# A change to a kernel

A Trainium2 kernel in raw Bass. Each change is traced through the code before it is run; then its result is given, and at the end why.

## The inputs

From the reference program:

~~~python
kernel_name = 'mk_lm_tower_d1_tok_ids256_r4_a9478b'
~~~

The reference program's inputs, by name, type and shape:

~~~text
x: int32 [128, 128]
L0_tok_emb_table: float32 [25001, 64]
L0_tok_geo_table: float32 [25001, 64]
L0_tok_visit_table: float32 [25001, 24]
L0_tok_w_item: float32 [64, 64]
L0_tok_b_item: float32 [64]
L0_tok_w_geo: float32 [64, 64]
L0_tok_b_geo: float32 [64]
L0_tok_w_visit: float32 [24, 64]
L0_tok_b_visit: float32 [64]
L0_tok_w_fuse: float32 [192, 64]
L0_tok_b_fuse: float32 [64]
L0_tok_ln_gamma: float32 [64]
L0_tok_ln_beta: float32 [64]
L0_attn_Wq: float32 [64, 64]
L0_attn_bq: float32 [64]
L0_attn_Wk: float32 [64, 64]
L0_attn_bk: float32 [64]
L0_attn_Wv: float32 [64, 64]
L0_attn_bv: float32 [64]
L0_attn_Wo: float32 [64, 64]
L0_attn_bo: float32 [64]
L0_ffn_attention_mask: float32 [8, 1, 1, 1024]
L0_ffn_wr: float32 [64, 1]
L0_ffn_br: float32 [1]
L0_ffn_w1: float32 [64, 256]
L0_ffn_b1: float32 [256]
L0_ffn_w2: float32 [256, 64]
L0_ffn_b2: float32 [64]
~~~

## The kernel

This version passes the check below. Parts that the changes do not touch are left out, as marked.

~~~python
from contextlib import ExitStack
import concourse.bass as bass
from concourse import mybir
F32 = mybir.dt.float32
F32R = mybir.dt.float32r
BF16 = mybir.dt.bfloat16
I32 = mybir.dt.int32
ALU = mybir.AluOpType
ACT = mybir.ActivationFunctionType
AX = mybir.AxisListType.X
P = 128
D = 64
VD = 24
FEAT = 2 * D + VD
HEADS = 4
HD = D // HEADS
VC = 32
HID = 4 * D
GB = 4
NG = P // GB
GT = GB * P
ROW = P // HEADS
KEEP = P // 2 - 1
LN_EPS = 1e-5
SCALE = HD ** -0.5
LOWEST = -3.0e38
FIRST = 4
TAIL = P - GB * 4
PARTS = ((0, TAIL), (TAIL, P))
DVE_SUMS = ((0, 16), (16, 8), (24, 16), (40, 8), (48, 8), (56, 8), (TAIL, 8), (P - GB, GB))
POOL_SUMS = ((64, 8), (72, 8), (80, 8), (88, 8), (96, 8), (104, 8), (TAIL + 8, 4))
ACT_SCALES = (2, 5)
STORES = "DPDDPDDPPPDPDPD"
SPLIT_ROUNDS = 4
_COLS = [
    ("w_q", P), ("w_k", P), ("w_v", P), ("w_1", HID),
    ("w_ig", P), ("w_vi", 2 * P), ("w_fe", P), ("w_fo", P), ("w_fv", P), ("w_2", 2 * D),
    ("w_o", D), ("ident", P),
    ("gamma", D), ("beta", D), ("bv", D), ("b2", D), ("wr", D), ("br", 1),
    ("b_ig", 1), ("b_vi", 1), ("b_fu", 1), ("b_q", 1), ("b_k", 1), ("b_1", 2),
]
COL, _at = {}, 0
for _n, _c in _COLS:
    COL[_n] = (_at, _at + _c)
    _at += _c
PACKED = _at
def build(nc, ids, table, packed, out):
    with ExitStack() as ctx:
        def sb(name, shape, dt=F32):
            return ctx.enter_context(nc.sbuf_tensor(name, shape, dt))
        def sem(name):
            return ctx.enter_context(nc.semaphore(name))
# ... lines 53 to 56 left out
        ident = w["ident"]
        ident_bf = sb("ident_bf", [P, P], BF16)
        ones = sb("ones", [P, P])
        g_tenth = sb("g_tenth", [P, D])
# ... lines 61 to 64 left out
        R = sb("R", [P, P, D])
        Y = sb("Y", [P, P, D])
        W = sb("W", [P, P])
        idx = [sb(f"idx{p}", [P, GB], I32) for p in range(2)]
        G = [sb(f"G{p}", [P, GB, FEAT]) for p in range(2)]
# ... lines 70 to 76 left out
        mv1, mv2, mv3 = (sb(f"mv{n}", [P, GB, 2]) for n in (1, 2, 3))
        ve1, ve2, ve3 = (sb(f"ve{n}", [P, GB]) for n in (1, 2, 3))
        rs1, rs2, rs3 = (sb(f"rs{n}", [P, GB]) for n in (1, 2, 3))
        rm1 = sb("rm1", [P, GB])
        minus_half = sb("minus_half", [P, GB])
        t1 = sb("t1", [P, GB, D])
        u = sb("u", [P, GB, D])
        u0 = sb("u0", [P, GB, D])
        x2 = sb("x2", [P, GB, D])
        x2t = sb("x2t", [P, 2 * P])
        q_s = [sb(f"q_s{p}", [P, GT]) for p in range(2)]
        k_s = [sb(f"k_s{p}", [P, GT]) for p in range(2)]
        V = [sb(f"V{p}", [P, GB, HEADS, VC]) for p in range(2)]
# ... lines 90 to 93 left out
        rsum = sb("rsum", [P, GB, HEADS])
        o = sb("o", [P, GB, P], BF16)
        o_t = sb("o_t", [P, GT], BF16)
        x3 = sb("x3", [P, GB, D])
        x3t = sb("x3t", [P, 2 * P])
        xw = sb("xw", [P, GB, D])
        hid = sb("hid", [P, 2, GT])
        wt_rank = sb("wt_rank", [P, P])
        left = sb("left", [P, P])
        top = sb("top", [P, 8])
        over = sb("over", [P, P])
# ... lines 105 to 109 left out
        psum = ctx.enter_context(nc.psum_tensor("psum", [P, 8, 512], F32))
        bank = [psum[:, n, :] for n in range(8)]
# ... lines 112 to 117 left out
        S = {n: sem(n) for n in (
            "idx_ready", "gv_ready", "gt_ready", "vt_ready", "gt_out", "vt_out", "ig_ready",
            "vi_ready",
            "cat_ready", "catv_ready", "fu_ready", "fused_ready", "ft_ready",
            "st1_ready", "mv1_ready", "ve1_ready", "rs1_ready", "rm1_ready", "t1_ready",
            "u0_ready", "u_ready", "h1_ready", "st2_ready", "mv2_ready",
            "ve2_ready", "rs2_ready", "x2_ready",
            "xt_ready", "x2t_ready", "q_ready", "k_ready", "v_ready",
            "qs_ready", "ks_ready", "v_out",
            "s_ready", "max_ready", "mt_ready", "max_t_ready", "max_row_in", "st_ready",
            "prob_ready", "pv_ready", "pvt_out", "pb_ready", "rsum_ready", "o_ready", "ot_ready", "o_t_ready", "wo_ready",
            "h2_ready", "st3_ready", "mv3_ready", "ve3_ready", "rs3_ready", "x3_ready",
            "xw_ready", "w_ready", "r_ready", "x3t_ready", "x3t_out", "f1_ready",
            "hid_ready", "f2_ready", "y_ready",
        )}
        wT_ready, vector_step, coefT_ready, cT_ready, coef_ready = (
            sem(n) for n in ("wT_ready", "vector_step", "coefT_ready", "cT_ready", "coef_ready"))
# ... lines 135 to 138 left out
        passed = sem("passed")
        def wait(eng, name, per, g, k=None, alone=False):
            k = per if k is None else k
            if type(g) is int:
                if g < 0:
                    return
                if g >= NG:
                    g, k = NG - 1, per
            eng.wait_ge(S[name], g * per + k)
            if alone and type(g) is not int:
                eng.sem_inc(passed, 1)
        def ends(eng, name, per, g, k=None, alone=False):
            if type(g) is int:
                wait(eng, name, per, g, k, alone)
        def on(g):
            return type(g) is not int or 0 <= g < NG
        def of(tile, g):
            return tile[:, bass.ds(g * GB, GB)]
        def pipeline(eng, step, ahead=2):
            turns = (NG - ahead - FIRST) // 2
            for i in range(-2, FIRST):
                step(i, i % 2, i // 2)
            with eng.Fori(0, turns) as t:
                for odd in range(2):
                    step(t * 2 + (FIRST + odd), odd, t + FIRST // 2)
            for i in range(FIRST + 2 * turns, NG + 2):
                step(i, i % 2, i // 2)
        def late(i):
            return type(i) is int and i >= NG
        def ffn_bank(d):
            return 1 if late(d + 1) else 6
        Q_BANKS, K_BANKS = (3, 4), (1, 2)
        def two_banks(banks, part=0):
            first, last = banks
            return psum[:, first:last + 1, part * 2 * P:(part + 1) * 2 * P]
        def by_row(tile):
            return tile.rearrange("p (r n) -> p r n", r=2)
        def slot(s):
            at = s % 2 * 2 + s // 2
            return slice(at * P, (at + 1) * P), at
        def wo_bank(e):
            return bank[3] if late(e + 1) else bank[6]
        block = ctx.enter_context(nc.Block())
        @block.sync
        def _(sp):
            sp.dma_start(ids_sb[:, :], ids).then_inc(ids_in, 16)
            sp.dma_start(wt[:, :], packed).then_inc(consts_in, 16)
            sp.wait_ge(zeros_ready, 3)
            def step(i, odd, half):
                c = i
                if on(c):
                    wait(sp, "max_t_ready", 1, c)
                    sp.dma_start(q_s[odd][HD:P:ROW, :].rearrange("h (b q) -> h b q", b=GB),
                                 max_t[:, :]).then_inc(S["max_row_in"], 16)
            pipeline(sp, step)
            def store(first, count):
                sp.dma_start(out[first:first + count, :, :].rearrange("b t d -> t b d"),
                             R[:, first:first + count, :]).then_inc(stored, 16)
            n_dve = n_pool = 0
            for who in STORES:
                if who == "D":
                    sp.wait_ge(summed, n_dve + 1)
                    store(*DVE_SUMS[n_dve])
                    n_dve += 1
                else:
                    sp.wait_ge(pool_summed, n_pool + 1)
                    store(*POOL_SUMS[n_pool])
                    n_pool += 1
            sp.wait_ge(stored, 16 * len(STORES))
        @block.gpsimd
        def _(pool):
            def fetch(g, par):
                wait(pool, "idx_ready", 1, g, alone=True)
                wait(pool, "gt_ready", 1, g - 2, alone=True)
                wait(pool, "gv_ready", 1, g - 2, alone=True)
                wait(pool, "u_ready", 1, g - 2, alone=True)
                for b in range(GB):
                    pool.indirect_dma_start(
                        G[par][:, b, :], None, table,
                        bass.IndirectOffsetOnAxis(ap=idx[par][:, b:b + 1], axis=0),
                    ).then_inc(gathered[par], 16)
            def rstd(ve, rs, src, dst, g):
                wait(pool, src, 1, g, alone=True)
                pool.tensor_tensor(rs[:, :], ve[:, :], minus_half[:, :], ALU.pow
                                   ).then_inc(S[dst], 1)
            def base(g, par):
                wait(pool, "h1_ready", 1, g - 1, alone=True)
                pool.tensor_tensor(
                    u0[:, :, :], of(valid, g).unsqueeze(2).to_broadcast([P, GB, D]),
                    b_tenth[:, :].unsqueeze(1).to_broadcast([P, GB, D]), ALU.mult
                ).then_inc(S["u0_ready"], 1)
                wait(pool, "u0_ready", 1, g, alone=True)
                pool.tensor_tensor(u[:, :, :], u0[:, :, :], G[par][:, :, 0:D], ALU.add
                                   ).then_inc(S["u_ready"], 1)
            def visit(g, par, g_half):
                pool.wait_ge(gathered[par], g_half * 64 + 64)
                wait(pool, "vt_ready", 1, g - 1, alone=True)
                pool.tensor_copy(gv[:, :, :], G[par][:, :, 2 * D:FEAT]).then_inc(S["gv_ready"], 1)
# ... lines 237 to 250 left out
            def add_routed(n):
                first, count = POOL_SUMS[n]
                part = slice(first, first + count)
                pool.tensor_tensor(Y[:, part, :], Y[:, part, :],
                                   coef[:, part].unsqueeze(2).to_broadcast([P, count, D]),
                                   ALU.mult).then_inc(pool_scaled, 1)
                pool.wait_ge(pool_scaled, n + 1)
                pool.tensor_tensor(R[:, part, :], R[:, part, :], Y[:, part, :], ALU.add
                                   ).then_inc(pool_summed, 1)
            def step(i, odd, half):
                a, d, nxt = i + 2, i - 2, i + 3
                if on(d):
                    rstd(ve3, rs3, "ve3_ready", "rs3_ready", d)
                if on(nxt):
                    fetch(nxt, 1 - odd)
                if on(a):
                    rstd(ve1, rs1, "ve1_ready", "rs1_ready", a)
                if on(d):
                    wait(pool, "x3_ready", 1, d, alone=True)
                    wait(pool, "w_ready", 1, d - 1, alone=True)
                    pool.tensor_tensor(xw[:, :, :], x3[:, :, :],
                                       w["wr"].unsqueeze(1).to_broadcast([P, GB, D]), ALU.mult
                                       ).then_inc(S["xw_ready"], 1)
                    pool.tensor_tensor(of(R, d), of(R, d), x3[:, :, :], ALU.add
                                       ).then_inc(S["r_ready"], 1)
                if on(nxt):
                    visit(nxt, 1 - odd, half + 1 + odd)
                    base(nxt, 1 - odd)
                if on(a):
                    rstd(ve2, rs2, "ve2_ready", "rs2_ready", a)
                if type(i) is int and i >= NG - 1:
                    pool.wait_ge(coef_ready, 1)
                    wait(pool, "y_ready", 1, TAIL // GB - 1)
                    last = len(POOL_SUMS) - 1
                    for n in (range(2, last) if i > NG else (i - NG + 1,)):
                        add_routed(n)
# ... lines 287 to 291 left out
        def _(act):
            def scale_routed(n):
                act.wait_ge(coef_ready, 1)
                wait(act, "y_ready", 1, TAIL // GB - 1)
                first, count = DVE_SUMS[n]
                for q in range(first, first + count):
                    last = act.activation(Y[:, q, :], Y[:, q, :], ACT.Copy, scale=coef[:, q:q + 1])
                last.then_inc(act_scaled, 1)
            act.wait_ge(consts_ready, 1)
            act.wait_ge(zeros_ready, 3)
            def attention_out(e):
                wait(act, "ot_ready", 1, e)
                ends(act, "wo_ready", 1, e - 1)
                act.activation(o_t[:, :], bank[5][:, 0:GT // 2].bitcast(BF16), ACT.Copy
                               ).then_inc(S["o_t_ready"], 1)
            def step(i, odd, half):
                a, b, c, e, d = i + 2, i + 1, i, i - 1, i - 2
                if on(a):
                    wait(act, "gt_ready", 1, a)
                    act.activation(ig_in[:, :], bank[4][:, :], ACT.Copy).then_inc(S["gt_out"], 1)
                    wait(act, "vt_ready", 1, a)
                    act.activation(vi_in[0:GB * VD, :], bank[5][0:GB * VD, 0:P], ACT.Copy
# ... lines 314 to 333 left out
                if on(c):
                    wait(act, "mt_ready", 1, c)
                    ends(act, "max_row_in", 16, c - 1)
                    act.activation(max_t[:, :], bank[0][0:GB * HEADS, 0:P], ACT.Copy
                                   ).then_inc(S["max_t_ready"], 1)
                if on(b):
                    wait(act, "q_ready", 2, b)
                    ends(act, "st_ready", HEADS, b - 2)
                    act.activation(by_row(q_s[1 - odd][:, :]), two_banks(Q_BANKS),
                                   ACT.Identity, bias=w["b_q"]).then_inc(S["qs_ready"], 1)
                if late(i):
                    scale_routed(ACT_SCALES[i - NG])
                if on(d):
                    wait(act, "x3t_ready", 1, d)
                    act.activation(x3t[:, :], bank[ffn_bank(d) + 1][:, 0:2 * P], ACT.Copy
                                   ).then_inc(S["x3t_out"], 1)
                if on(e) and late(i):
                    attention_out(e)
                if on(d):
                    ends(act, "f2_ready", 1, d - 1)
                    for m in range(2):
                        wait(act, "f1_ready", 4, d)
                        act.activation(by_row(hid[:, m, :]), two_banks((ffn_bank(d), ffn_bank(d) + 1), m),
                                       ACT.Gelu_apprx_tanh, bias=w["b_1"][:, m:m + 1]
                                       ).then_inc(S["hid_ready"], 1)
                for h in range(HEADS):
                    if on(c):
                        ends(act, "pv_ready", 1, c - 1)
                        wait(act, "st_ready", HEADS, c, h + 1)
                        act.activation(prob[:, :, h, :],
                                       bank[h].rearrange("p (b q) -> p b q", b=GB),
                                       ACT.Exp, scale=SCALE).then_inc(S["prob_ready"], 1)
                    if h == 0 and on(e) and not late(i):
                        attention_out(e)
            pipeline(act, step)
        @block.vector
        def _(dve):
            dve.wait_ge(ids_in, 16)
            dve.tensor_scalar(idx_all[:, :], ids_sb[:, :], 0, 25000, ALU.max, ALU.min
# ... lines 373 to 375 left out
            dve.wait_ge(ids_ready, 2)
            dve.tensor_copy(idx[0][:, :], of(idx_all, 0)).then_inc(S["idx_ready"], 1)
            dve.memset(ones[:, :], 1.0)
            dve.wait_ge(consts_in, 16)
            dve.tensor_copy(wo_part[:, 0, :], w["w_o"])
            dve.tensor_copy(ident_bf[:, :], ident)
            dve.tensor_scalar(g_tenth[:, :], w["gamma"], 0.1, None, ALU.mult)
            dve.tensor_scalar(b_tenth[:, :], w["beta"], 0.1, None, ALU.mult
                              ).then_inc(vector_step, 1)
# ... lines 385 to 397 left out
            def stats(src, st, done, g):
                for b in range(GB):
                    last = dve.bn_stats(st[:, b, :], src(b))
                last.then_inc(S[done], 1)
            def moments(st, mv, ve, st_done, mv_done, ve_done, g):
                wait(dve, st_done, 1, g, alone=True)
                for b in range(GB):
                    last = dve.bn_aggr(mv[:, b, :], st[:, b, :])
                last.then_inc(S[mv_done], 1)
                wait(dve, mv_done, 1, g)
                dve.tensor_scalar(ve[:, :], mv[:, :, 1], LN_EPS, None, ALU.add
                                  ).then_inc(S[ve_done], 1)
            def normalize(dst, src, mv, rs, done, g):
                for b in range(GB):
                    last = dve.tensor_scalar(dst[:, b, :], src(b), mv[:, b, 0:1], rs[:, b:b + 1],
                                             ALU.subtract, ALU.mult)
                last.then_inc(S[done], 1)
            def kept(g):
                return lambda s: R[:, bass.ds(g * GB + s, 1), :].rearrange("p b d -> p (b d)")
            ft = bank[5][:, 0:GB * D].rearrange("p (b d) -> p b d", b=GB)
            n = [setup_steps]
            def done(ins):
                n[0] += 1
                ins.then_inc(vector_step, 1)
                dve.wait_ge(vector_step, n[0])
            def take_weights(part):
                rows = slice(0, PARTS[part][1] - PARTS[part][0])
                dve.wait_ge(wT_ready, part + 1)
                done(dve.tensor_scalar(wt_rank[rows, :], bank[4 * (1 - part)][rows, 0:P],
                                       w["br"][rows, :], None, ALU.add))
            def rounds(part, r0, r1):
                rows = slice(0, PARTS[part][1] - PARTS[part][0])
                for r in range(r0, r1):
                    src = left if r else wt_rank
                    done(dve.max(top[rows, :], src[rows, :]))
                    done(dve.match_replace(left[rows, :], top[rows, :], src[rows, :], LOWEST))
# ... lines 434 to 449 left out
            def take_coef(part):
                dve.wait_ge(cT_ready, part + 1)
                first, end = PARTS[part]
                dve.tensor_copy(coef[:, first:end], bank[4][:, 0:end - first]
                                ).then_inc(coef_ready, 1)
                dve.wait_ge(coef_ready, part + 1)
            def add_routed(n):
                first, count = DVE_SUMS[n]
                part = slice(first, first + count)
                if n in ACT_SCALES:
                    dve.wait_ge(act_scaled, ACT_SCALES.index(n) + 1)
                else:
                    dve.tensor_tensor(Y[:, part, :], Y[:, part, :],
                                      coef[:, part].unsqueeze(2).to_broadcast([P, count, D]),
                                      ALU.mult).then_inc(scaled, 1)
                    dve.wait_ge(scaled, n + 1 - sum(m < n for m in ACT_SCALES))
                dve.tensor_tensor(R[:, part, :], R[:, part, :], Y[:, part, :], ALU.add
                                  ).then_inc(summed, 1)
            def ffn_out(d):
                wait(dve, "f2_ready", 1, d)
                dve.tensor_tensor(
                    of(Y, d), bank[ffn_bank(d) + 1][:, 0:GB * D].rearrange("p (b d) -> p b d", b=GB),
                    w["b2"].unsqueeze(1).to_broadcast([P, GB, D]), ALU.add
                ).then_inc(S["y_ready"], 1)
            def maxima(c, heads):
                for h in heads:
                    wait(dve, "s_ready", HEADS, c, h + 1)
                    dve.tensor_reduce(neg_max[:, GB * h:GB * h + GB],
                                      bank[h].rearrange("p (b k) -> p b k", b=GB),
                                      AX, ALU.max, negate=True).then_inc(S["max_ready"], 1)
            def step(i, odd, half):
# ... lines 481 to 484 left out
                if on(d):
                    wait(dve, "wo_ready", 1, d)
                    dve.tensor_tensor(of(R, d), of(R, d),
                                      wo_bank(d)[:, 0:GB * D].rearrange("p (b d) -> p b d", b=GB),
                                      ALU.add).then_inc(S["h2_ready"], 1)
                if on(b):
                    moments(st2, mv2, ve2, "st2_ready", "mv2_ready", "ve2_ready", b)
                if on(d):
                    wait(dve, "h2_ready", 1, d, alone=True)
                    stats(kept(d), st3, "st3_ready", d)
                if on(c):
                    maxima(c, (0,))
                if on(d):
                    moments(st3, mv3, ve3, "st3_ready", "mv3_ready", "ve3_ready", d)
                if on(c):
                    maxima(c, (1,))
                if type(i) is int and i == NG - 2:
                    take_weights(0)
                if on(b):
                    wait(dve, "rs2_ready", 1, b)
                    ends(dve, "xt_ready", 1, b - 1)
                    normalize(x2, kept(b), mv2, rs2, "x2_ready", b)
                if on(c):
                    maxima(c, (2, 3))
                if late(i):
                    add_routed(1 if i == NG else 4)
                if on(d):
                    wait(dve, "rs3_ready", 1, d)
                    ends(dve, "r_ready", 1, d - 1)
                    ends(dve, "x3t_ready", 1, d - 1)
                    normalize(x3, kept(d), mv3, rs3, "x3_ready", d)
                if on(e):
                    pv = bank[5][:, :].rearrange("p (b h d) -> p b h d", b=GB, h=HEADS)
                    wait(dve, "pb_ready", 1, e)
# ... lines 519 to 525 left out
                if on(b):
                    wait(dve, "k_ready", 2, b)
                    ends(dve, "st_ready", HEADS, b - 2)
                    dve.tensor_scalar(by_row(k_s[1 - odd][:, :]), two_banks(K_BANKS), w["b_k"],
                                      None, ALU.add).then_inc(S["ks_ready"], 1)
                if on(a):
                    wait(dve, "ft_ready", 1, a, alone=True)
                    stats(lambda s: ft[:, s, :], st1, "st1_ready", a)
                if on(a):
                    moments(st1, mv1, ve1, "st1_ready", "mv1_ready", "ve1_ready", a)
                    for s in range(GB):
                        last = dve.scalar_tensor_tensor(t1[:, s, :], ft[:, s, :], mv1[:, s, 0:1],
                                                        g_tenth[:, :], ALU.subtract, ALU.mult)
                    last.then_inc(S["t1_ready"], 1)
                if on(b):
                    wait(dve, "v_ready", 1, b)
                    ends(dve, "pv_ready", 1, b - 2)
                    dve.tensor_tensor(
                        V[1 - odd][:, :, :, 0:HD],
                        bank[4][:, 0:GB * D].rearrange("p (b h d) -> p b h d", b=GB, h=HEADS),
                        w["bv"].rearrange("p (h d) -> p h d", h=HEADS).unsqueeze(1).to_broadcast(
                            [P, GB, HEADS, HD]), ALU.add).then_inc(S["v_out"], 1)
                if on(a):
                    wait(dve, "t1_ready", 1, a, alone=True)
                    ends(dve, "u_ready", 1, a)
                    wait(dve, "rs1_ready", 1, a, alone=True)
                    dve.tensor_tensor(rm1[:, :], rs1[:, :], of(valid, a), ALU.mult
                                      ).then_inc(S["rm1_ready"], 1)
                    wait(dve, "rm1_ready", 1, a, alone=True)
                    for s in range(GB):
                        last = dve.scalar_tensor_tensor(kept(a)(s), t1[:, s, :], rm1[:, s:s + 1],
                                                        u[:, s, :], ALU.mult, ALU.add)
                    last.then_inc(S["h1_ready"], 1)
                if on(a):
                    wait(dve, "h1_ready", 1, a, alone=True)
                    stats(kept(a), st2, "st2_ready", a)
                if on(d):
# ... lines 563 to 588 left out
            ffn_out(NG - 1)
            wait(dve, "y_ready", 1, NG - 1)
            add_routed(7)
        @block.tensor
        def _(pe):
            pe.wait_ge(consts_ready, 1)
            pe.wait_ge(zeros_ready, 3)
            mm = nc.tensor.matmul
            def attention_t(e):
                ends(pe, "o_ready", 1, e)
                wait(pe, "t1_ready", 1, e + 3)
                for s in range(GB):
                    last = mm(bank[5][:, s * P // 2:(s + 1) * P // 2].bitcast(BF16),
                              o[:, s, :], ident_bf[:, :], start=True, stop=True,
                              is_transpose=True)
                last.then_inc(S["ot_ready"], 1)
            def project(e):
                wait(pe, "o_t_ready", 1, e)
                if late(e + 1):
                    ends(pe, "prob_ready", GB, e)
                else:
                    ends(pe, "hid_ready", 2, e - 1)
                for s in range(GB):
                    for n in range(3):
                        last = mm(wo_bank(e)[:, s * D:(s + 1) * D],
                                  o_t[0:D + 1, s * P:(s + 1) * P], wo_part[0:D + 1, n, :],
                                  start=(n == 0), stop=(n == 2))
                last.then_inc(S["wo_ready"], 1)
            def ffn_second(d):
                wait(pe, "hid_ready", 2, d)
                for s in range(GB):
                    for m in range(2):
                        last = mm(bank[ffn_bank(d) + 1][:, s * D:(s + 1) * D],
                                  hid[:, m, slot(s)[0]], w["w_2"][:, m * D:(m + 1) * D],
                                  start=(m == 0), stop=(m == 1))
                last.then_inc(S["f2_ready"], 1)
            def weights_t(part):
                first, end = PARTS[part]
                wait(pe, "w_ready", 1, end // GB - 1)
                wait(pe, "v_out", 1, NG - 2 + part)
                mm(bank[4 * (1 - part)][0:end - first, 0:P], W[:, first:end], ident,
                   start=True, stop=True, is_transpose=True).then_inc(wT_ready, 1)
            def coefficients(part):
                rows = slice(0, PARTS[part][1] - PARTS[part][0])
                pe.wait_ge(coefT_ready, part + 1)
                mm(bank[4][:, rows], coef_t[rows, :], ident[rows, rows],
                   start=True, stop=True, is_transpose=True).then_inc(cT_ready, 1)
            def values(odd):
                for s in range(GB):
                    for h in range(HEADS):
                        last = mm(bank[5][h * VC:(h + 1) * VC, s * P:(s + 1) * P],
                                  V[1 - odd][:, s, h, :], prob[:, slot(s)[1], h, :],
                                  start=True, stop=True, tile_position=(0, h * VC))
                last.then_inc(S["pv_ready"], 1)
            def values_back(e):
                wait(pe, "pvt_out", 1, e)
                for s in range(GB):
                    last = mm(bank[5][:, s * P:(s + 1) * P], pv_t[:, s * P:(s + 1) * P], ident,
                              start=True, stop=True, is_transpose=True)
                last.then_inc(S["pb_ready"], 1)
            def scores_t(odd, at):
                tok = slice(at * P, (at + 1) * P)
                for h in range(HEADS):
                    rows = slice(ROW * h, ROW * h + ROW)
                    last = mm(bank[h][:, tok], k_s[odd][rows, tok], q_s[odd][rows, tok],
                              start=True, stop=True, tile_position=(ROW * h, 0))
                    if at == GB - 1:
                        last.then_inc(S["st_ready"], 1)
            def step(i, odd, half):
# ... lines 658 to 668 left out
                    last.then_inc(S["gt_ready"], 1)
                if on(a):
                    wait(pe, "gv_ready", 1, a)
                    ends(pe, "t1_ready", 1, a - 1)
                    wait(pe, "o_t_ready", 1, a - 4)
                    mm(bank[5][0:GB * VD, 0:P], gv[:, :, :].rearrange("p b d -> p (b d)"), ident,
                       start=True, stop=True, is_transpose=True).then_inc(S["vt_ready"], 1)
                if on(c):
                    wait(pe, "ks_ready", 1, c)
# ... lines 678 to 705 left out
                if on(a):
                    wait(pe, "catv_ready", 1, a)
                    mm(bank[6][:, 0:2 * P], w["w_fv"], catv[:, :], start=True, stop=False)
                    for n, wf in enumerate(("w_fe", "w_fo")):
                        last = mm(bank[6][:, 0:2 * P], w[wf],
                                  cat[:, :].rearrange("p (r s q) -> p s r q", r=2, s=2)[:, n],
                                  start=False, stop=(n == 1))
                    last.then_inc(S["fu_ready"], 1)
                if on(b):
                    wait(pe, "x2_ready", 1, b)
                    ends(pe, "gt_out", 1, b + 1)
                    for j in range(2):
# ... lines 718 to 740 left out
                if on(d):
                    wait(pe, "x3_ready", 1, d)
                    ends(pe, "catv_ready", 1, d + 4)
                    for j in range(2):
                        last = mm(bank[ffn_bank(d) + 1][:, j * P:(j + 1) * P],
                                  x3[:, 2 * j:2 * j + 2, :].rearrange("p r d -> p (r d)"),
                                  ident, start=True, stop=True, is_transpose=True)
                    last.then_inc(S["x3t_ready"], 1)
                if on(e) and late(i):
                    attention_t(e)
                    project(e)
                if type(i) is int and i == NG + 1:
                    ffn_second(NG - 2)
                if on(a):
                    wait(pe, "fused_ready", 1, a)
                    wait(pe, "o_ready", 1, a - 3)
                    for n in range(2):
                        last = mm(bank[5][:, n * P:(n + 1) * P], fused[:, n * P:(n + 1) * P],
# ... lines 759 to 775 left out
                    last.then_inc(S["v_ready"], 1)
                if on(c):
                    wait(pe, "max_row_in", 16, c)
                    wait(pe, "qs_ready", 1, c + 1)
                    wait(pe, "ks_ready", 1, c + 1)
                    for at in range(GB):
                        if at == GB - 1 and type(c) is int and c == NG - 1:
                            coefficients(0)
                        scores_t(odd, at)
                if on(e) and not late(i):
                    attention_t(e)
                if on(d) and not late(i):
                    ffn_second(d)
                if on(e) and not late(i):
                    project(e)
            pipeline(pe, step)
            coefficients(1)
            ffn_second(NG - 1)
def kernel(x, L0_tok_emb_table, L0_tok_geo_table, L0_tok_visit_table, L0_tok_w_item,
           L0_tok_b_item, L0_tok_w_geo, L0_tok_b_geo, L0_tok_w_visit, L0_tok_b_visit,
           L0_tok_w_fuse, L0_tok_b_fuse, L0_tok_ln_gamma, L0_tok_ln_beta, L0_attn_Wq, L0_attn_bq,
           L0_attn_Wk, L0_attn_bk, L0_attn_Wv, L0_attn_bv, L0_attn_Wo, L0_attn_bo,
           L0_ffn_attention_mask, L0_ffn_wr, L0_ffn_br, L0_ffn_w1, L0_ffn_b1, L0_ffn_w2,
           L0_ffn_b2):
    import numpy as np
    import concourse.bacc as bacc
    from concourse.bass_utils import run_bass_kernel_spmd
    c = {n: np.zeros((P, b - a), np.float32) for n, (a, b) in COL.items()}
    def per_head(wt):
        wide = np.zeros((wt.shape[0], HEADS, ROW), np.float32)
        wide[:, :, :HD] = wt.reshape(wt.shape[0], HEADS, HD)
        return wide.reshape(wt.shape[0], P)
    for n, src in (("w_q", L0_attn_Wq), ("w_k", L0_attn_Wk)):
        c[n][:D] = c[n][D:] = per_head(np.asarray(src).T)
    c["w_v"][:D, :D] = c["w_v"][D:, D:] = np.asarray(L0_attn_Wv).T
    c["w_1"][:D] = c["w_1"][D:] = np.asarray(L0_ffn_w1)
    c["w_ig"][:D, :D] = np.asarray(L0_tok_w_item)
    c["w_ig"][D:, D:] = np.asarray(L0_tok_w_geo)
    for s in range(GB):
        at = (s // 2) * P + (s % 2) * D
        c["w_vi"][s * VD:(s + 1) * VD, at:at + D] = np.asarray(L0_tok_w_visit)
    wf = np.asarray(L0_tok_w_fuse)
    c["w_fe"][:, :D] = c["w_fo"][:, D:] = wf[:P]
    c["w_fv"][:D, :D] = c["w_fv"][D:, D:] = wf[P:]
    c["w_2"][:, :D], c["w_2"][:, D:] = np.asarray(L0_ffn_w2)[:P], np.asarray(L0_ffn_w2)[P:]
    c["w_o"][:D], c["w_o"][D] = np.asarray(L0_attn_Wo).T, np.asarray(L0_attn_bo)
    c["ident"][:] = np.eye(P, dtype=np.float32)
    for n, src in (("gamma", L0_tok_ln_gamma), ("beta", L0_tok_ln_beta), ("bv", L0_attn_bv),
                   ("b2", L0_ffn_b2), ("wr", L0_ffn_wr), ("br", L0_ffn_br)):
        c[n][:] = np.asarray(src).reshape(1, -1)
    c["b_ig"][:D, 0], c["b_ig"][D:, 0] = np.asarray(L0_tok_b_item), np.asarray(L0_tok_b_geo)
    for n, src in (("b_vi", L0_tok_b_visit), ("b_fu", L0_tok_b_fuse)):
        c[n][:D, 0] = c[n][D:, 0] = np.asarray(src)
    for n, src in (("b_q", L0_attn_bq), ("b_k", L0_attn_bk)):
        c[n][:, 0] = per_head(np.asarray(src).reshape(1, D))[0]
    c["b_1"][:, 0], c["b_1"][:, 1] = np.asarray(L0_ffn_b1)[:P], np.asarray(L0_ffn_b1)[P:]
    c["b_k"][HD::ROW] = 1.0
    arrays = {
        "ids": np.ascontiguousarray(np.asarray(x).T),
        "table": np.concatenate([np.asarray(L0_tok_emb_table), np.asarray(L0_tok_geo_table),
                                 np.asarray(L0_tok_visit_table)], axis=1),
        "packed": np.concatenate([c[n] for n, _ in _COLS], axis=1),
    }
    nc = bacc.Bacc("TRN2", target_bir_lowering=False, num_devices=1)
    args = [nc.dram_tensor(n, a.shape, mybir.dt.from_np(a.dtype), kind="ExternalInput").ap()
            for n, a in arrays.items()]
    out = nc.dram_tensor("out", (P, P, D), F32, kind="ExternalOutput").ap()
    build(nc, *args, out)
    r = run_bass_kernel_spmd(nc, [arrays], core_ids=[0])
    return r.results[0]["out"]
~~~

## The check

Each version is built for the chip and then run in the instruction-level simulator with its race detector on. The run must end, and the outputs must be finite and agree with the reference within bounds. A version can fail by a data race, a semaphore race, a deadlock, NaN or inf, wrong values, a read of memory that it has not written, or a refusal by the build. The simulator fills memory that was never written with NaN and refuses most reads of bytes that still belong to an earlier tile. The race detector takes semaphore waits and drains, with what follows from them, as order. Queue order serves between TensorE's matmuls and transposes, except in the row-tile case below; on another engine it does not order a compute instruction's write after an earlier compute instruction's read, whatever the distance. It also counts as data races, when nothing orders them, two engines on one PSUM bank and 32-partition quadrant, reads included; two matmuls from different row tiles of one tiling mode into one bank and quadrant; and two Pool instructions in which different Q7 cores both read or both write the same 16 partitions, the cores being counted from each operand's start partition. A wait on an engine's compute instruction covers its earlier compute instructions. Most reads of SBUF or PSUM bytes last written under another tensor's name are refused, padding included.

## Change 1, to the kernel above

~~~diff
--- before.py
+++ after.py
@@ -34,10 +34,10 @@
 SPLIT_ROUNDS = 4
 _COLS = [
     ("w_q", P), ("w_k", P), ("w_v", P), ("w_1", HID),
-    ("w_ig", P), ("w_vi", 2 * P), ("w_fe", P), ("w_fo", P), ("w_fv", P), ("w_2", 2 * D),
+    ("w_ig", P), ("w_vi", 2 * P), ("w_f", D), ("w_fv", P), ("w_2", 2 * D),
     ("w_o", D), ("ident", P),
-    ("gamma", D), ("beta", D), ("bv", D), ("b2", D), ("wr", D), ("br", 1),
-    ("b_ig", 1), ("b_vi", 1), ("b_fu", 1), ("b_q", 1), ("b_k", 1), ("b_1", 2),
+    ("gamma", D), ("beta", D), ("bv", D), ("wr", D), ("br", 1),
+    ("b_ig", 1), ("b_vi", 1), ("b_fu", 1), ("b_q", 1), ("b_k", 1), ("b_1", 2), ("b_2", 1),
 ]
 COL, _at = {}, 0
 for _n, _c in _COLS:
@@ -79,9 +79,12 @@
         rs1, rs2, rs3 = (sb(f"rs{n}", [P, GB]) for n in (1, 2, 3))
         rm1 = sb("rm1", [P, GB])
         minus_half = sb("minus_half", [P, GB])
+        c1 = sb("c1", [P, GB, D])
         t1 = sb("t1", [P, GB, D])
+        s1 = sb("s1", [P, GB, D])
         u = sb("u", [P, GB, D])
         u0 = sb("u0", [P, GB, D])
+        c2 = sb("c2", [P, GB, D])
         x2 = sb("x2", [P, GB, D])
         x2t = sb("x2t", [P, 2 * P])
         q_s = [sb(f"q_s{p}", [P, GT]) for p in range(2)]
@@ -94,10 +97,13 @@
         rsum = sb("rsum", [P, GB, HEADS])
         o = sb("o", [P, GB, P], BF16)
         o_t = sb("o_t", [P, GT], BF16)
+        c3 = sb("c3", [P, GB, D])
         x3 = sb("x3", [P, GB, D])
         x3t = sb("x3t", [P, 2 * P])
         xw = sb("xw", [P, GB, D])
         hid = sb("hid", [P, 2, GT])
+        loaded = sb("loaded", [1, 1])
+        y_t = sb("y_t", [P, 2 * P])
         wt_rank = sb("wt_rank", [P, P])
         left = sb("left", [P, P])
         top = sb("top", [P, 8])
@@ -119,7 +125,7 @@
             "idx_ready", "gv_ready", "gt_ready", "vt_ready", "gt_out", "vt_out", "ig_ready",
             "vi_ready",
             "cat_ready", "catv_ready", "fu_ready", "fused_ready", "ft_ready",
-            "st1_ready", "mv1_ready", "ve1_ready", "rs1_ready", "rm1_ready", "t1_ready",
+            "st1_ready", "mv1_ready", "ve1_ready", "rs1_ready", "rm1_ready", "c1_ready", "t1_ready", "s1_ready", "c2_ready", "c3_ready",
             "u0_ready", "u_ready", "h1_ready", "st2_ready", "mv2_ready",
             "ve2_ready", "rs2_ready", "x2_ready",
             "xt_ready", "x2t_ready", "q_ready", "k_ready", "v_ready",
@@ -128,7 +134,7 @@
             "prob_ready", "pv_ready", "pvt_out", "pb_ready", "rsum_ready", "o_ready", "ot_ready", "o_t_ready", "wo_ready",
             "h2_ready", "st3_ready", "mv3_ready", "ve3_ready", "rs3_ready", "x3_ready",
             "xw_ready", "w_ready", "r_ready", "x3t_ready", "x3t_out", "f1_ready",
-            "hid_ready", "f2_ready", "y_ready",
+            "hid_ready", "f2_ready", "yt_ready", "yb_ready", "y_ready",
         )}
         wT_ready, vector_step, coefT_ready, cT_ready, coef_ready = (
             sem(n) for n in ("wT_ready", "vector_step", "coefT_ready", "cT_ready", "coef_ready"))
@@ -299,11 +305,11 @@
                 last.then_inc(act_scaled, 1)
             act.wait_ge(consts_ready, 1)
             act.wait_ge(zeros_ready, 3)
-            def attention_out(e):
-                wait(act, "ot_ready", 1, e)
-                ends(act, "wo_ready", 1, e - 1)
-                act.activation(o_t[:, :], bank[5][:, 0:GT // 2].bitcast(BF16), ACT.Copy
-                               ).then_inc(S["o_t_ready"], 1)
+            def ffn_copy(d):
+                wait(act, "f2_ready", 1, d)
+                ends(act, "yb_ready", 1, d - 1)
+                act.activation(y_t[:, :], bank[ffn_bank(d) + 1][:, 0:2 * P], ACT.Identity,
+                               bias=w["b_2"]).then_inc(S["yt_ready"], 1)
             def step(i, odd, half):
                 a, b, c, e, d = i + 2, i + 1, i, i - 1, i - 2
                 if on(a):
@@ -344,11 +350,12 @@
                 if late(i):
                     scale_routed(ACT_SCALES[i - NG])
                 if on(d):
+                    act.activation(loaded[:, :], w["b_q"][0:1, :], ACT.Gelu_apprx_tanh)
                     wait(act, "x3t_ready", 1, d)
                     act.activation(x3t[:, :], bank[ffn_bank(d) + 1][:, 0:2 * P], ACT.Copy
                                    ).then_inc(S["x3t_out"], 1)
-                if on(e) and late(i):
-                    attention_out(e)
+                if type(i) is int and i == NG + 1:
+                    ffn_copy(NG - 2)
                 if on(d):
                     ends(act, "f2_ready", 1, d - 1)
                     for m in range(2):
@@ -363,9 +370,10 @@
                         act.activation(prob[:, :, h, :],
                                        bank[h].rearrange("p (b q) -> p b q", b=GB),
                                        ACT.Exp, scale=SCALE).then_inc(S["prob_ready"], 1)
-                    if h == 0 and on(e) and not late(i):
-                        attention_out(e)
+                    if h == 1 and on(d) and not late(i):
+                        ffn_copy(d)
             pipeline(act, step)
+            ffn_copy(NG - 1)
         @block.vector
         def _(dve):
             dve.wait_ge(ids_in, 16)
@@ -407,11 +415,14 @@
                 wait(dve, mv_done, 1, g)
                 dve.tensor_scalar(ve[:, :], mv[:, :, 1], LN_EPS, None, ALU.add
                                   ).then_inc(S[ve_done], 1)
-            def normalize(dst, src, mv, rs, done, g):
-                for b in range(GB):
-                    last = dve.tensor_scalar(dst[:, b, :], src(b), mv[:, b, 0:1], rs[:, b:b + 1],
-                                             ALU.subtract, ALU.mult)
-                last.then_inc(S[done], 1)
+            def over_features(column):
+                return column.unsqueeze(2).to_broadcast([P, GB, D])
+            def center(dst, src, mv, done):
+                dve.tensor_tensor(dst[:, :, :], src, over_features(mv[:, :, 0]), ALU.subtract
+                                  ).then_inc(S[done], 1)
+            def scale(dst, src, rs, done):
+                dve.tensor_tensor(dst[:, :, :], src[:, :, :], over_features(rs[:, :]), ALU.mult
+                                  ).then_inc(S[done], 1)
             def kept(g):
                 return lambda s: R[:, bass.ds(g * GB + s, 1), :].rearrange("p b d -> p (b d)")
             ft = bank[5][:, 0:GB * D].rearrange("p (b d) -> p b d", b=GB)
@@ -466,10 +477,9 @@
                 dve.tensor_tensor(R[:, part, :], R[:, part, :], Y[:, part, :], ALU.add
                                   ).then_inc(summed, 1)
             def ffn_out(d):
-                wait(dve, "f2_ready", 1, d)
-                dve.tensor_tensor(
-                    of(Y, d), bank[ffn_bank(d) + 1][:, 0:GB * D].rearrange("p (b d) -> p b d", b=GB),
-                    w["b2"].unsqueeze(1).to_broadcast([P, GB, D]), ALU.add
+                wait(dve, "yb_ready", 1, d)
+                dve.tensor_copy(
+                    of(Y, d), bank[ffn_bank(d) + 1][:, 0:GB * D].rearrange("p (b d) -> p b d", b=GB)
                 ).then_inc(S["y_ready"], 1)
             def maxima(c, heads):
                 for h in heads:
@@ -489,6 +499,7 @@
                                       ALU.add).then_inc(S["h2_ready"], 1)
                 if on(b):
                     moments(st2, mv2, ve2, "st2_ready", "mv2_ready", "ve2_ready", b)
+                    center(c2, of(R, b), mv2, "c2_ready")
                 if on(d):
                     wait(dve, "h2_ready", 1, d, alone=True)
                     stats(kept(d), st3, "st3_ready", d)
@@ -496,6 +507,7 @@
                     maxima(c, (0,))
                 if on(d):
                     moments(st3, mv3, ve3, "st3_ready", "mv3_ready", "ve3_ready", d)
+                    center(c3, of(R, d), mv3, "c3_ready")
                 if on(c):
                     maxima(c, (1,))
                 if type(i) is int and i == NG - 2:
@@ -503,7 +515,8 @@
                 if on(b):
                     wait(dve, "rs2_ready", 1, b)
                     ends(dve, "xt_ready", 1, b - 1)
-                    normalize(x2, kept(b), mv2, rs2, "x2_ready", b)
+                    wait(dve, "c2_ready", 1, b)
+                    scale(x2, c2, rs2, "x2_ready")
                 if on(c):
                     maxima(c, (2, 3))
                 if late(i):
@@ -512,7 +525,8 @@
                     wait(dve, "rs3_ready", 1, d)
                     ends(dve, "r_ready", 1, d - 1)
                     ends(dve, "x3t_ready", 1, d - 1)
-                    normalize(x3, kept(d), mv3, rs3, "x3_ready", d)
+                    wait(dve, "c3_ready", 1, d)
+                    scale(x3, c3, rs3, "x3_ready")
                 if on(e):
                     pv = bank[5][:, :].rearrange("p (b h d) -> p b h d", b=GB, h=HEADS)
                     wait(dve, "pb_ready", 1, e)
@@ -531,12 +545,17 @@
                 if on(a):
                     wait(dve, "ft_ready", 1, a, alone=True)
                     stats(lambda s: ft[:, s, :], st1, "st1_ready", a)
+                if on(e):
+                    wait(dve, "ot_ready", 1, e)
+                    dve.tensor_copy(o_t[:, :], bank[4][:, 2 * P:4 * P].bitcast(BF16)
+                                    ).then_inc(S["o_t_ready"], 1)
                 if on(a):
                     moments(st1, mv1, ve1, "st1_ready", "mv1_ready", "ve1_ready", a)
-                    for s in range(GB):
-                        last = dve.scalar_tensor_tensor(t1[:, s, :], ft[:, s, :], mv1[:, s, 0:1],
-                                                        g_tenth[:, :], ALU.subtract, ALU.mult)
-                    last.then_inc(S["t1_ready"], 1)
+                    center(c1, ft, mv1, "c1_ready")
+                    wait(dve, "c1_ready", 1, a)
+                    dve.tensor_tensor(t1[:, :, :], c1[:, :, :],
+                                      g_tenth[:, :].unsqueeze(1).to_broadcast([P, GB, D]), ALU.mult
+                                      ).then_inc(S["t1_ready"], 1)
                 if on(b):
                     wait(dve, "v_ready", 1, b)
                     ends(dve, "pv_ready", 1, b - 2)
@@ -552,10 +571,10 @@
                     dve.tensor_tensor(rm1[:, :], rs1[:, :], of(valid, a), ALU.mult
                                       ).then_inc(S["rm1_ready"], 1)
                     wait(dve, "rm1_ready", 1, a, alone=True)
-                    for s in range(GB):
-                        last = dve.scalar_tensor_tensor(kept(a)(s), t1[:, s, :], rm1[:, s:s + 1],
-                                                        u[:, s, :], ALU.mult, ALU.add)
-                    last.then_inc(S["h1_ready"], 1)
+                    scale(s1, t1, rm1, "s1_ready")
+                    wait(dve, "s1_ready", 1, a)
+                    dve.tensor_tensor(of(R, a), s1[:, :, :], u[:, :, :], ALU.add
+                                      ).then_inc(S["h1_ready"], 1)
                 if on(a):
                     wait(dve, "h1_ready", 1, a, alone=True)
                     stats(kept(a), st2, "st2_ready", a)
@@ -595,10 +614,10 @@
             pe.wait_ge(zeros_ready, 3)
             mm = nc.tensor.matmul
             def attention_t(e):
-                ends(pe, "o_ready", 1, e)
-                wait(pe, "t1_ready", 1, e + 3)
+                wait(pe, "o_ready", 1, e)
+                ends(pe, "gt_out", 1, e + 3)
                 for s in range(GB):
-                    last = mm(bank[5][:, s * P // 2:(s + 1) * P // 2].bitcast(BF16),
+                    last = mm(bank[4][:, 2 * P + s * D:2 * P + (s + 1) * D].bitcast(BF16),
                               o[:, s, :], ident_bf[:, :], start=True, stop=True,
                               is_transpose=True)
                 last.then_inc(S["ot_ready"], 1)
@@ -616,12 +635,20 @@
                 last.then_inc(S["wo_ready"], 1)
             def ffn_second(d):
                 wait(pe, "hid_ready", 2, d)
-                for s in range(GB):
-                    for m in range(2):
-                        last = mm(bank[ffn_bank(d) + 1][:, s * D:(s + 1) * D],
-                                  hid[:, m, slot(s)[0]], w["w_2"][:, m * D:(m + 1) * D],
-                                  start=(m == 0), stop=(m == 1))
+                for m in range(2):
+                    for r in range(2):
+                        last = mm(bank[ffn_bank(d) + 1][r * D:(r + 1) * D, 0:2 * P],
+                                  w["w_2"][:, m * D:(m + 1) * D],
+                                  hid[:, m, r * 2 * P:(r + 1) * 2 * P],
+                                  start=(m == 0), stop=(m == 1), tile_position=(0, r * D))
                 last.then_inc(S["f2_ready"], 1)
+            def ffn_back(d):
+                wait(pe, "yt_ready", 1, d)
+                for j in range(2):
+                    last = mm(bank[ffn_bank(d) + 1][:, j * P:(j + 1) * P],
+                              y_t[:, j * P:(j + 1) * P], ident, start=True, stop=True,
+                              is_transpose=True)
+                last.then_inc(S["yb_ready"], 1)
             def weights_t(part):
                 first, end = PARTS[part]
                 wait(pe, "w_ready", 1, end // GB - 1)
@@ -669,8 +696,7 @@
                     last.then_inc(S["gt_ready"], 1)
                 if on(a):
                     wait(pe, "gv_ready", 1, a)
-                    ends(pe, "t1_ready", 1, a - 1)
-                    wait(pe, "o_t_ready", 1, a - 4)
+                    ends(pe, "c1_ready", 1, a - 1)
                     mm(bank[5][0:GB * VD, 0:P], gv[:, :, :].rearrange("p b d -> p (b d)"), ident,
                        start=True, stop=True, is_transpose=True).then_inc(S["vt_ready"], 1)
                 if on(c):
@@ -706,10 +732,10 @@
                 if on(a):
                     wait(pe, "catv_ready", 1, a)
                     mm(bank[6][:, 0:2 * P], w["w_fv"], catv[:, :], start=True, stop=False)
-                    for n, wf in enumerate(("w_fe", "w_fo")):
-                        last = mm(bank[6][:, 0:2 * P], w[wf],
+                    for n in range(2):
+                        last = mm(bank[6][n * D:(n + 1) * D, 0:2 * P], w["w_f"],
                                   cat[:, :].rearrange("p (r s q) -> p s r q", r=2, s=2)[:, n],
-                                  start=False, stop=(n == 1))
+                                  start=False, stop=True, tile_position=(0, n * D))
                     last.then_inc(S["fu_ready"], 1)
                 if on(b):
                     wait(pe, "x2_ready", 1, b)
@@ -746,11 +772,13 @@
                                   x3[:, 2 * j:2 * j + 2, :].rearrange("p r d -> p (r d)"),
                                   ident, start=True, stop=True, is_transpose=True)
                     last.then_inc(S["x3t_ready"], 1)
+                if on(e):
+                    attention_t(e)
                 if on(e) and late(i):
-                    attention_t(e)
                     project(e)
                 if type(i) is int and i == NG + 1:
                     ffn_second(NG - 2)
+                    ffn_back(NG - 2)
                 if on(a):
                     wait(pe, "fused_ready", 1, a)
                     wait(pe, "o_ready", 1, a - 3)
@@ -782,15 +810,16 @@
                         if at == GB - 1 and type(c) is int and c == NG - 1:
                             coefficients(0)
                         scores_t(odd, at)
-                if on(e) and not late(i):
-                    attention_t(e)
                 if on(d) and not late(i):
                     ffn_second(d)
                 if on(e) and not late(i):
                     project(e)
+                if on(d) and not late(i):
+                    ffn_back(d)
             pipeline(pe, step)
             coefficients(1)
             ffn_second(NG - 1)
+            ffn_back(NG - 1)
 def kernel(x, L0_tok_emb_table, L0_tok_geo_table, L0_tok_visit_table, L0_tok_w_item,
            L0_tok_b_item, L0_tok_w_geo, L0_tok_b_geo, L0_tok_w_visit, L0_tok_b_visit,
            L0_tok_w_fuse, L0_tok_b_fuse, L0_tok_ln_gamma, L0_tok_ln_beta, L0_attn_Wq, L0_attn_bq,
@@ -815,16 +844,16 @@
         at = (s // 2) * P + (s % 2) * D
         c["w_vi"][s * VD:(s + 1) * VD, at:at + D] = np.asarray(L0_tok_w_visit)
     wf = np.asarray(L0_tok_w_fuse)
-    c["w_fe"][:, :D] = c["w_fo"][:, D:] = wf[:P]
+    c["w_f"][:] = wf[:P]
     c["w_fv"][:D, :D] = c["w_fv"][D:, D:] = wf[P:]
     c["w_2"][:, :D], c["w_2"][:, D:] = np.asarray(L0_ffn_w2)[:P], np.asarray(L0_ffn_w2)[P:]
     c["w_o"][:D], c["w_o"][D] = np.asarray(L0_attn_Wo).T, np.asarray(L0_attn_bo)
     c["ident"][:] = np.eye(P, dtype=np.float32)
     for n, src in (("gamma", L0_tok_ln_gamma), ("beta", L0_tok_ln_beta), ("bv", L0_attn_bv),
-                   ("b2", L0_ffn_b2), ("wr", L0_ffn_wr), ("br", L0_ffn_br)):
+                   ("wr", L0_ffn_wr), ("br", L0_ffn_br)):
         c[n][:] = np.asarray(src).reshape(1, -1)
     c["b_ig"][:D, 0], c["b_ig"][D:, 0] = np.asarray(L0_tok_b_item), np.asarray(L0_tok_b_geo)
-    for n, src in (("b_vi", L0_tok_b_visit), ("b_fu", L0_tok_b_fuse)):
+    for n, src in (("b_vi", L0_tok_b_visit), ("b_fu", L0_tok_b_fuse), ("b_2", L0_ffn_b2)):
         c[n][:D, 0] = c[n][D:, 0] = np.asarray(src)
     for n, src in (("b_q", L0_attn_bq), ("b_k", L0_attn_bk)):
         c[n][:, 0] = per_head(np.asarray(src).reshape(1, D))[0]
~~~

### Trace

1. The hunks, in order.
 - `_COLS`: `w_fe`/`w_fo` become `w_f` (64 columns), `b2` becomes the column `b_2`.
 - New SBUF tiles: `c1`, `s1`, `c2`, `c3`, `loaded`, `y_t`.
 - New semaphores: `c1_ready`, `s1_ready`, `c2_ready`, `c3_ready`, `yt_ready`, `yb_ready`.
 - ScalarE: `attention_out` goes and `ffn_copy` comes (bank 7 or 2 to `y_t`), plus a one-element Gelu into `loaded`.
 - VectorE: `normalize` splits into `center` and `scale`; `ffn_out` becomes a copy after `yb_ready`; `o_t` is copied here from bank 4, columns 256:512; `t1` and `h1` are split.
 - TensorE: `attention_t` targets bank 4, columns 256:512, and moves before the `ft` matmuls; `ffn_second` uses two column tiles; `ffn_back` is new; the `vt` waits change; `w_f` goes into two column tiles.
 - Host packing follows.

2. Does the fused product stay the same? `w_fv` opens bank 6 with `start=True` over 128 partitions and columns 0:256. Then n=0 adds on partitions 0:64 and n=1 on 64:128, both `start=False`, with `cat` read at n as before. The old `w_fe` was nonzero only in output rows 0:64 and `w_fo` only in 64:128. The bits are set in all four quadrants by the opening matmul, so both halves accumulate. All three use all 128 rows, so no row tiles differ. Closed.

3. `ffn_second`: `hid[:, m, r*256:(r+1)*256]` holds positions at=2r and 2r+1. From `slot`, at=2r+j means s=2j+r. For m=0, r=0 starts quadrants 0,1 and r=1 starts quadrants 2,3; the zero region is bank by written quadrants, so neither clears the other. For m=1 both add. `ffn_copy` adds `b_2`, filled on both halves. `ffn_back` transposes column block j to columns j*128 + r*64 + d = s*64 + d. `ffn_out` reads these as `(b d)`. Check s=1: r=1, j=0, columns 64:128. Check s=2: r=0, j=1, columns 128:192. Values hold.

4. `y_t` reuse: in the loop `ends` emits nothing. `ffn_copy(d)` waits `f2_ready` of d, and PE issued `ffn_back(d-1)` before `ffn_second(d)`, with matmuls completing in program order. The read of `y_t` is therefore finished. Transposing back over bank 7 waits `yt_ready`, which follows the ScalarE read. Tail: `ffn_bank(NG-2)` is 6, done at i=NG+1 on both engines; `NG-1` uses bank 2 after the pipeline on both. Counts reach 32 each. Where `ffn_out(d)` stands inside the step is left out.

5. Split arithmetic: `moments` has a wait on `mv_done` before `center`, so `mv` is complete. `scale(x2, ...)` waits `c2_ready`, `x3` waits `c3_ready`, `t1` waits `c1_ready`, and `R` waits `s1_ready`. Is `c2` overwritten while read? Between x2's scale and the next `center(c2)` stand waits on `rm1_ready` and `h1_ready`, VectorE's own later instructions, which cover the earlier read. `c3` closes likewise; `c1` by `t1_ready`, `s1` by `h1_ready`. Broadcast operands are one value per feature of a [128, 4] column, and ft is the only PSUM input of its instruction.

6. `loaded` is written by one engine only and never read; its source `b_q` comes from `packed`, behind `consts_ready`. It adds no reader except this one of `b_q`.

7. `o_t` write against the earlier `project(e-1)` read: VectorE waits `wo_ready` for d=e-1 at the head of the same step. Closed. Format: 256 fp32 columns give 512 bf16 columns, matching `[P, GT]`.

8. `vt(a)` loses `o_t_ready` of a-4. That wait guarded the old bank-5 copy, which is gone. Bank 5 is now last read by `center(c1)` of a-1. For integer steps `ends` waits on it. In the loop the cover would come from a wait for the previous `v_out` before bank 4 is rewritten by `gt`, since V follows c1 on VectorE; those lines are left out.

9. Bank 4 now has a new tenant. Middle trip, i=10: a=12, b=11, e=9. PE issues, in printed order, `attention_t(9)` into `bank[4][:, 2 * P + s * D:...]`, increments `ot_ready`, then the `ft` matmuls for a=12, then the part that ends in `last.then_inc(S["v_ready"], 1)` for b=11. VectorE reads V from `bank[4][:, 0:GB * D]`, so those V matmuls write bank 4 columns 0:256 on all 128 partitions.
 VectorE runs `wait ft_ready` for 12, the `st1` statistics, `wait(dve, "ot_ready", 1, e)`, then the copy of `bank[4][:, 2 * P:4 * P]`. Columns are disjoint, but the Trainium skill's PSUM page makes the unit of collision bank by quadrant, reads included.

10. Does anything hold the V matmuls until the `o_t` copy is done? The only printed wait on `o_t_ready` of e is in `project(e)`, which comes after V and `scores_t`. A PE wait could also cover it through a later VectorE instruction: `ve1`, `c1` or `t1` of a. The new `c1_ready` is waited by PE only for a-1, at the next `vt`, and there only in the integer steps. The V lines are partly left out and unchanged. An `o_t_ready` wait for e there is impossible in the passing code, because `attention_t(e)` was issued after V in that step and PE would have blocked itself. A wait on `t1_ready` of a there would have made the passing code's unconditional `wait(pe, "t1_ready", 1, e + 3)` in `attention_t` redundant, since e+3 is a; this is an indication, not proof. No printed line needs such a wait: V's operands come from `x2t`, which depends on b.

11. The opposite direction: could V be safe because the copy runs early? `ft_ready` fires before V, but VectorE first does four `bn_stats` and only then reads bank 4. PE may be in V meanwhile. Timing gives no order. The later V read on VectorE waits `v_ready`, which orders only that read. The next `gt` write is a step later and does not help.

12. ScalarE's `q_s` read covers banks 3 and 4 as well. `attention_t(e)` waits `o_ready` of e and, for integers, `gt_out`; neither names `qs_ready` of b. Where q is issued is left out, so this stays a second possible conflict in the same bank.

13. Deadlock: `attention_t(e)` earlier needs only `o_ready` of e, which `ft` already waited for. The VectorE copy needs `ot_ready`, issued before `ft`. `project` then gets `o_t_ready`, and `ffn_back` gets `yt_ready` after exponentials h=0,1, whose scores precede it on PE. No cycle appears.

14. Weighing: values, reuse and wait counts hold. The fault met first is bank 4: V matmuls of b on PE against the VectorE copy to `o_t` of e, with no printed order and little room for a hidden one. The forecast is a data race through a PSUM bank conflict, with the left-out V waits as the remaining doubt.

Verdict before the run: it fails with a data race (chance of passing: 30 in 100).

### Result

The version failed with a data race.

~~~text
PsumBankConflict: PSUM bank conflict (core 0): Activation READ(psum) and the earlier PE WRITE(psum) both use PSUM bank 4, partitions 0-31, and nothing orders them: the earlier instruction is PE instruction #146 and engine Activation is only synchronized with PE instructions through #140.
Prior Instruction I-2405 :  PE Matmult out=[dt.bfloat16@psum_set+4992:[[8192, 128], [1, 128]]] in=[dt.bfloat16@ident_bf_set:[[128, 128], [1, 128]], dt.bfloat16@o_set+384:[[512, 128], [1, 128]]] start_tensor_calc=True stop_tensor_calc=True is_transpose=True tile_size=(128, 128) tile_position=(0, 0)  update:S[ot_ready]++1
Current Instruction I-641 : ACT Activation wait:S[st_ready]>=4 out=[dt.float32@q_s0_set:[[512, 128], [1, 512]]] in=[dt.float32@psum_set+1536:[[4096, 128], [512, 2], [1, 256]], dt.float32@wt_set+1796:[[1801, 128], [1, 1]], 1, 0] func=ActivationFunctionType.Identity  update:S[qs_ready]++1
~~~

## Trying a fix

Step 12 found it: I-2405 is `attention_t`'s last transpose, PE #146; I-641 is ScalarE's `q_s` read, synchronized only through #140. `attention_t` must wait for `qs_ready` of e+2. Step 9's conflict needs `o_t_ready` before V, hence the copy ahead of the `ft_ready` wait.

~~~diff
--- before.py
+++ after.py
@@ -538,4 +538,8 @@
                         rsum[:, :, :].unsqueeze(3).to_broadcast([P, GB, HEADS, HD]), ALU.mult
                     ).then_inc(S["o_ready"], 1)
+                if on(e):
+                    wait(dve, "ot_ready", 1, e)
+                    dve.tensor_copy(o_t[:, :], bank[4][:, 2 * P:4 * P].bitcast(BF16)
+                                    ).then_inc(S["o_t_ready"], 1)
                 if on(b):
                     wait(dve, "k_ready", 2, b)
@@ -546,8 +550,4 @@
                     wait(dve, "ft_ready", 1, a, alone=True)
                     stats(lambda s: ft[:, s, :], st1, "st1_ready", a)
-                if on(e):
-                    wait(dve, "ot_ready", 1, e)
-                    dve.tensor_copy(o_t[:, :], bank[4][:, 2 * P:4 * P].bitcast(BF16)
-                                    ).then_inc(S["o_t_ready"], 1)
                 if on(a):
                     moments(st1, mv1, ve1, "st1_ready", "mv1_ready", "ve1_ready", a)
@@ -617,4 +617,5 @@
                 wait(pe, "o_ready", 1, e)
                 ends(pe, "gt_out", 1, e + 3)
+                wait(pe, "qs_ready", 1, e + 2)
                 for s in range(GB):
                     last = mm(bank[4][:, 2 * P + s * D:2 * P + (s + 1) * D].bitcast(BF16),
@@ -775,4 +776,5 @@
                 if on(e):
                     attention_t(e)
+                    wait(pe, "o_t_ready", 1, e)
                 if on(e) and late(i):
                     project(e)
~~~

The transposes now follow ScalarE's read, and V follows the copy to `o_t`. The message itself speaks against a deadlock: `mt_ready` and `q_ready`, waited before that read, lie at or before #140. The moved copy needs only `ot_ready`, which precedes `ft`; `wait` clamps e+2 at the tail. The remaining risk is a later conflict in left-out lines, such as one on banks 5 to 7. Passing is more likely than not. Chance of passing: 70 in 100.

The patched version passed the check.

The pass bears out the ordering of the `q_s` read before the transposes; the patched version was not run on a chip. It cures that fault and keeps the move to bank 4. The `o_t_ready` wait rests on V lines left out, was not tested alone, and may be more order than needed. In change 1 the copy to `o_t` stood after the `ft_ready` wait; now the `ft` matmuls, which write bank 5, wait for the copy. By the printed lines the `o_t_ready` wait could also stand after `ft`, before the V matmuls; that was not run.

## Why change 1 failed

The rule is in the message and on the Trainium skill's PSUM page: two engines on one bank and quadrant need an order, even at disjoint columns. Before the change the transpose wrote bank 5, outside `Q_BANKS`, and in every step that is not late came after the `qs_ready` wait that stands before `scores_t`. By that page an overlap on trn2 raises `PSUM_COLLISION` and can corrupt the read, so a chip would be exposed; not run.

The trace in hindsight. The verdict named the right kind of fault but rested on another pair: steps 9 to 11 and 14 chose the V matmuls against the VectorE copy to `o_t`. The reported pair stands in step 12 as a "second possible conflict".

Whether the V pair was a fault stays open: it was not reported, and step 10 leaned on unprinted V lines and an inference. The patched version orders it in any case, since PE waits for `o_t_ready` of e right after `attention_t(e)`.

Step 5 is false in one reason: "`c3` closes likewise", by `rm1_ready` and `h1_ready`. From i=30, a=32 and `on(a)` is false, so those waits are absent up to i=33. The `st3_ready` and `mv3_ready` waits before `center(c3...)` cover the earlier read. Its phrase "one value per feature" is also wrong for `over_features`: each [128, 4] column holds one value per partition and group member, repeated over the 64 features.

Step 8's loop cover was a guess about left-out lines.

Step 13 is false in "needs only `o_ready` of e": in the integer steps `attention_t` also waits for `gt_out` of e+3, as step 12 says. This adds no cycle, since where `on(b)` holds the `x2_ready` block earlier in the PE step already waits for `gt_out` of b+1, which is e+3; at i=31 and i=32 e+3 is clamped to 31, which PE has already waited for by i=30.

To carry over. When a matmul output moves into free columns of another PSUM bank or earlier in the step, list every other engine's access to that bank in the same 32-partition quadrants, multi-bank reads such as `two_banks` included, and find the semaphore waits or drains that order each against the new write, directly or through other instructions. Between TensorE's own matmuls and transposes queue order serves, except across row tiles of one tiling mode in one bank and quadrant.
